# Pair-dot write-out and read-back split per half-chunk: `dots` on two partition ranges, a per-half DRAM scratch, per-half semaphores

A Trainium2 kernel in raw Bass, reviewed for correctness before it was run.

## The reference

~~~python
import numpy as np
import jax
import jax.numpy as jnp
def _softmax(x, axis=-1):
    return jax.nn.softmax(x, axis=axis)
def _gelu(x):
    return jax.nn.gelu(x, approximate=True)
def _silu(x):
    return jax.nn.silu(x)
def _sigmoid(x):
    return jax.nn.sigmoid(x)
def _layernorm(x, axis=-1, eps=1e-05):
    m = jnp.mean(x, axis=axis, keepdims=True)
    v = jnp.var(x, axis=axis, keepdims=True)
    return (x - m) / jnp.sqrt(v + eps)
def _scatter_add(tgt, idx, src, axis=0):
    return tgt.at[idx].add(src)
def _segment_sum(src, seg, n):
    return jax.ops.segment_sum(src, seg, n)
kernel_name = 'mk_rec_standalone_d1_rec_r8_645f4d'
def setup_inputs(seed: int=0):
    np.random.seed(seed)
    _w = jnp.asarray
    def _rec_inputs():
        import jax
        import jax.numpy as jnp
        _rk = jax.random.key(seed)
        r_dense_x = 8.7408e-05 + 1.0001 * jax.random.normal(jax.random.fold_in(_rk, 1), (512, 13), jnp.float32)
        r_sparse_x = jnp.stack([jax.random.randint(jax.random.fold_in(jax.random.fold_in(_rk, 2), 0), (512,), 0, 49999, jnp.int32), jax.random.randint(jax.random.fold_in(jax.random.fold_in(_rk, 2), 1), (512,), 0, 6250, jnp.int32), jax.random.randint(jax.random.fold_in(jax.random.fold_in(_rk, 2), 2), (512,), 0, 6250, jnp.int32), jax.random.randint(jax.random.fold_in(jax.random.fold_in(_rk, 2), 3), (512,), 0, 49998, jnp.int32), jax.random.randint(jax.random.fold_in(jax.random.fold_in(_rk, 2), 4), (512,), 1, 49999, jnp.int32), jax.random.randint(jax.random.fold_in(jax.random.fold_in(_rk, 2), 5), (512,), 1, 6250, jnp.int32), jax.random.randint(jax.random.fold_in(jax.random.fold_in(_rk, 2), 6), (512,), 0, 49995, jnp.int32), jax.random.randint(jax.random.fold_in(jax.random.fold_in(_rk, 2), 7), (512,), 1, 6250, jnp.int32), jax.random.randint(jax.random.fold_in(jax.random.fold_in(_rk, 2), 8), (512,), 0, 6250, jnp.int32), jax.random.randint(jax.random.fold_in(jax.random.fold_in(_rk, 2), 9), (512,), 3, 49999, jnp.int32), jax.random.randint(jax.random.fold_in(jax.random.fold_in(_rk, 2), 10), (512,), 2, 49998, jnp.int32), jax.random.randint(jax.random.fold_in(jax.random.fold_in(_rk, 2), 11), (512,), 0, 49997, jnp.int32), jax.random.randint(jax.random.fold_in(jax.random.fold_in(_rk, 2), 12), (512,), 0, 6250, jnp.int32), jax.random.randint(jax.random.fold_in(jax.random.fold_in(_rk, 2), 13), (512,), 0, 49999, jnp.int32), jax.random.randint(jax.random.fold_in(jax.random.fold_in(_rk, 2), 14), (512,), 1, 49994, jnp.int32), jax.random.randint(jax.random.fold_in(jax.random.fold_in(_rk, 2), 15), (512,), 2, 6250, jnp.int32), jax.random.randint(jax.random.fold_in(jax.random.fold_in(_rk, 2), 16), (512,), 1, 6250, jnp.int32), jax.random.randint(jax.random.fold_in(jax.random.fold_in(_rk, 2), 17), (512,), 0, 6250, jnp.int32), jax.random.randint(jax.random.fold_in(jax.random.fold_in(_rk, 2), 18), (512,), 1, 6250, jnp.int32), jax.random.randint(jax.random.fold_in(jax.random.fold_in(_rk, 2), 19), (512,), 0, 49998, jnp.int32), jax.random.randint(jax.random.fold_in(jax.random.fold_in(_rk, 2), 20), (512,), 1, 6250, jnp.int32), jax.random.randint(jax.random.fold_in(jax.random.fold_in(_rk, 2), 21), (512,), 1, 49997, jnp.int32), jax.random.randint(jax.random.fold_in(jax.random.fold_in(_rk, 2), 22), (512,), 3, 49998, jnp.int32), jax.random.randint(jax.random.fold_in(jax.random.fold_in(_rk, 2), 23), (512,), 2, 6250, jnp.int32), jax.random.randint(jax.random.fold_in(jax.random.fold_in(_rk, 2), 24), (512,), 2, 6250, jnp.int32), jax.random.randint(jax.random.fold_in(jax.random.fold_in(_rk, 2), 25), (512,), 2, 49998, jnp.int32)], axis=1)
        return (r_dense_x, r_sparse_x)
    r_dense_x, r_sparse_x = _rec_inputs()
    def _L0_rec_setup():
        import jax, jax.numpy as jnp
        import numpy as np
        N_FEAT = 27
        LI = np.array([i for i in range(N_FEAT) for j in range(i)])
        LJ = np.array([j for i in range(N_FEAT) for j in range(i)])
        def _mlp(x, Ws, bs):
            for W, b in zip(Ws, bs):
                x = jax.nn.relu(x @ W + b)
            return x
        key = jax.random.key(seed)
        ks = jax.random.split(key, 32)
        B, V, D = (4096, 6250, 128)
        bot = [13, 512, 256, 128]
        top = [479, 1024, 1024, 512, 256, 1]
        inp = {'dense_x': jax.random.normal(ks[0], (B, 13), dtype=jnp.float32), 'sparse_x': jax.random.randint(ks[1], (B, 26), 0, V, dtype=jnp.int64), 'emb': jax.random.normal(ks[2], (26, V, D), dtype=jnp.float32) * 0.01}
        for i in range(3):
            inp[f'bw{i}'] = jax.random.normal(ks[3 + i], (bot[i], bot[i + 1]), dtype=jnp.float32) * (1.0 / np.sqrt(bot[i]))
            inp[f'bb{i}'] = jnp.zeros((bot[i + 1],), dtype=jnp.float32)
        for i in range(5):
            inp[f'tw{i}'] = jax.random.normal(ks[8 + i], (top[i], top[i + 1]), dtype=jnp.float32) * (1.0 / np.sqrt(top[i]))
            inp[f'tb{i}'] = jnp.zeros((top[i + 1],), dtype=jnp.float32)
        return inp
    _L0_rec_all = _L0_rec_setup()
    _L0_rec_in = {k: v for k, v in _L0_rec_all.items() if k in ('emb', 'bw0', 'bb0', 'bw1', 'bb1', 'bw2', 'bb2', 'tw0', 'tb0', 'tw1', 'tb1', 'tw2', 'tb2', 'tw3', 'tb3', 'tw4', 'tb4')}
    del _L0_rec_all
    return {'r_dense_x': r_dense_x, 'r_sparse_x': r_sparse_x, 'L0_rec_emb': _L0_rec_in['emb'], 'L0_rec_bw0': _L0_rec_in['bw0'], 'L0_rec_bb0': _L0_rec_in['bb0'], 'L0_rec_bw1': _L0_rec_in['bw1'], 'L0_rec_bb1': _L0_rec_in['bb1'], 'L0_rec_bw2': _L0_rec_in['bw2'], 'L0_rec_bb2': _L0_rec_in['bb2'], 'L0_rec_tw0': _L0_rec_in['tw0'], 'L0_rec_tb0': _L0_rec_in['tb0'], 'L0_rec_tw1': _L0_rec_in['tw1'], 'L0_rec_tb1': _L0_rec_in['tb1'], 'L0_rec_tw2': _L0_rec_in['tw2'], 'L0_rec_tb2': _L0_rec_in['tb2'], 'L0_rec_tw3': _L0_rec_in['tw3'], 'L0_rec_tb3': _L0_rec_in['tb3'], 'L0_rec_tw4': _L0_rec_in['tw4'], 'L0_rec_tb4': _L0_rec_in['tb4']}
def reference(r_dense_x, r_sparse_x, L0_rec_emb, L0_rec_bw0, L0_rec_bb0, L0_rec_bw1, L0_rec_bb1, L0_rec_bw2, L0_rec_bb2, L0_rec_tw0, L0_rec_tb0, L0_rec_tw1, L0_rec_tb1, L0_rec_tw2, L0_rec_tb2, L0_rec_tw3, L0_rec_tb3, L0_rec_tw4, L0_rec_tb4):
    import jax
    import jax.numpy as jnp
    def _L0_rec_ref(dense_x, sparse_x, emb, bw0, bb0, bw1, bb1, bw2, bb2, tw0, tb0, tw1, tb1, tw2, tb2, tw3, tb3, tw4, tb4):
        import jax, jax.numpy as jnp
        import numpy as np
        N_FEAT = 27
        LI = np.array([i for i in range(N_FEAT) for j in range(i)])
        LJ = np.array([j for i in range(N_FEAT) for j in range(i)])
        def _mlp(x, Ws, bs):
            for W, b in zip(Ws, bs):
                x = jax.nn.relu(x @ W + b)
            return x
        B = dense_x.shape[0]
        bot_out = _mlp(dense_x, [bw0, bw1, bw2], [bb0, bb1, bb2])
        gathered = jnp.take_along_axis(emb[None, :, :, :], sparse_x.T[None, :, :, None].astype(jnp.int32) * 0, 0) if False else jnp.stack([emb[t][sparse_x[:, t]] for t in range(emb.shape[0])], axis=1)
        features = jnp.concatenate([bot_out[:, None, :], gathered], axis=1)
        Z = jnp.einsum('bnd,bmd->bnm', features, features)
        interact = Z[:, LI, LJ]
        x = jnp.concatenate([bot_out, interact], axis=1)
        return _mlp(x, [tw0, tw1, tw2, tw3, tw4], [tb0, tb1, tb2, tb3, tb4])
    y = _L0_rec_ref(r_dense_x, r_sparse_x, L0_rec_emb, L0_rec_bw0, L0_rec_bb0, L0_rec_bw1, L0_rec_bb1, L0_rec_bw2, L0_rec_bb2, L0_rec_tw0, L0_rec_tb0, L0_rec_tw1, L0_rec_tb1, L0_rec_tw2, L0_rec_tb2, L0_rec_tw3, L0_rec_tb3, L0_rec_tw4, L0_rec_tb4)
    return y
_drawn_inputs = setup_inputs
def setup_inputs(seed=0):
    import zlib
    import numpy as np
    out = dict(_drawn_inputs(seed))
    spreads = {'L0_rec_bb0': (0.0, 0.282),
     'L0_rec_bb1': (0.0, 0.268),
     'L0_rec_bb2': (0.0, 0.1),
     'L0_rec_tb0': (0.0, 0.1),
     'L0_rec_tb1': (0.0, 0.1),
     'L0_rec_tb2': (0.0, 0.1),
     'L0_rec_tb3': (0.0, 0.1)}
    factors = {'L0_rec_emb': 4.327}
    for name, (base, spread) in spreads.items():
        noise = np.random.default_rng([zlib.crc32(name.encode()), seed]).standard_normal(out[name].shape)
        drawn = base * np.exp(spread * noise) if base else spread * noise
        out[name] = jnp.asarray(drawn.astype(out[name].dtype))
    for name, factor in factors.items():
        out[name] = (out[name] * factor).astype(out[name].dtype)
    return out
~~~

## The kernel before

This version passed the check below.

~~~python
from contextlib import ExitStack
import numpy as np
import concourse.bass as bass
from concourse import mybir
from concourse.alu_op_type import AluOpType as ALU
F32 = mybir.dt.float32
F32R = mybir.dt.float32r
I32 = mybir.dt.int32
U32 = mybir.dt.uint32
ACT = mybir.ActivationFunctionType
P = 128
BATCH, DENSE = 512, 13
CHUNKS = BATCH // P
TABLES, VOCAB, DIM = 26, 6250, 128
FEATS = TABLES + 1
QUAD = 32
HALVES = 2
HALF = P // HALVES
PER_GATHER = P // HALF
GATHERS = TABLES // PER_GATHER
LOT = 4
LOTS = -(-GATHERS // LOT)
QUADS = P // QUAD
GROUPS = HALF // QUADS
BANKS = 4
BANK_GROUPS = GROUPS // BANKS
HOPS = (FEATS - 1) // 2
PAIR_TILES = 3
TILE_FEATS = FEATS // PAIR_TILES
PAIR_ROWS = TILE_FEATS * HOPS
COLS = FEATS - 1
FIRST_ROWS = 16
B0, B1, B2 = 512, 256, 128
T0, T1, T2, T3 = 1024, 1024, 512, 256
NB = 512
SMALL = 8
def pair_order():
    tiles = []
    for i in range(PAIR_TILES):
        for p in range(PAIR_ROWS):
            n, h = i * TILE_FEATS + p // HOPS, p % HOPS
            if n == FEATS - 1:
                a, b = n, HOPS + h
            elif n + h + 1 < COLS:
                a, b = n + h + 1, n
            else:
                a, b = n + 1, n + h + 1 - COLS
            tiles.append((a, b))
    return tiles
def pair_weights(w, bias):
    out = np.zeros((PAIR_TILES, P, w.shape[1]), w.dtype)
    for at, (a, b) in enumerate(pair_order()):
        out[at // PAIR_ROWS, at % PAIR_ROWS] = w[DIM + a * (a - 1) // 2 + b]
    out[PAIR_TILES - 1, PAIR_ROWS] = bias
    return out
def by_partition(w):
    k, n = w.shape
    return np.ascontiguousarray(w.reshape(k // P, P, n).transpose(1, 0, 2).reshape(P, k // P * n))
def flat(ap, offset, dims):
    return bass.AP(tensor=ap.tensor, offset=offset, ap=dims)
def after(eng, sem, count):
    if count > 0:
        eng.wait_ge(sem, count)
def rec_kernel(nc, x_turned, sparse, emb, bw, small, w0_bot, w0_pairs, w1, w2, w3_in, top_rows, scratch, out):
    with ExitStack() as ctx:
        def sb(name, shape, dt=F32, scope=ctx):
            return scope.enter_context(nc.sbuf_tensor(name, shape, dt))
        def sem(name):
            return ctx.enter_context(nc.semaphore(name))
        w0h = sb("w0h", [P, PAIR_TILES, T0], F32R)
        w1h = sb("w1h", [P, T0 // P, T1], F32R)
        w2h = sb("w2h", [P, T1 // P, T2], F32R)
        with ExitStack() as early:
            w0r = sb("w0r", [P, PAIR_TILES, T0], F32, early)
            w1r = sb("w1r", [P, T0 // P, T1], F32, early)
            w2r = sb("w2r", [P, T1 // P, T2], F32, early)
        w0l = sb("w0l", [P, PAIR_TILES, T0], F32R)
        w1l = sb("w1l", [P, T0 // P, T1], F32R)
        w2l = sb("w2l", [P, T1 // P, T2], F32R)
        bot_part = sb("bot_part", [P, CHUNKS - 1, T0])
        w3 = sb("w3", [P, T2 // P, T3])
        small_in = sb("small_in", [P, SMALL])
        c0, c1, c2, bias4 = small_in[:, 0:4], small_in[:, 4:6], small_in[:, 6:7], small_in[:, 7:8]
        ident = sb("ident", [P, P])
        botT = sb("botT", [P, BATCH])
        rows = sb("rows", [P, HALVES * GATHERS, DIM])
        featT = sb("featT", [P, HALVES, HALF, QUAD])
        pairs = sb("pairs", [P, PAIR_TILES, P])
        index = sb("index", [P, CHUNKS, HALVES * GATHERS], U32)
        with ExitStack() as early:
            index_raw = sb("index_raw", [P, CHUNKS, HALVES * GATHERS], I32, early)
            index_tmp = sb("index_tmp", [P, CHUNKS, HALVES * GATHERS], F32, early)
            index_base = sb("index_base", [P, CHUNKS, HALVES * GATHERS], I32, early)
            x0T = sb("x0T", [DENSE, BATCH], F32, early)
            v0 = sb("v0", [DENSE, B0], F32, early)
            v1 = sb("v1", [P, B0 // P, B1], F32, early)
            v2 = sb("v2", [P, B1 // P, B2], F32, early)
            h0T = sb("h0T", [P, B0 // P, BATCH], F32, early)
            h1T = sb("h1T", [P, B1 // P, BATCH], F32, early)
        dots = sb("dots", [FEATS, COLS, P])
        y2T = sb("y2T", [P, T2 // P, P])
        top = sb("top", [P, T1 + T2 + 2 * T3])
        bias1, bias2 = top[:, 0:T1], top[:, T1:T1 + T2]
        bias3, w4 = top[:, T1 + T2:T1 + T2 + T3], top[:, T1 + T2 + T3:]
        with ExitStack() as early:
            botTh = sb("botTh", [P, BATCH], F32R, early)
            botTl = sb("botTl", [P, BATCH], F32R, early)
        y_evac = sb("y_evac", [P, 2, NB])
        with ExitStack() as early:
            wbh = sb("wbh", [P, T0], F32R, early)
            wbr = sb("wbr", [P, T0], F32, early)
        with ExitStack() as early:
            sb("wbh_again", [P, T0], F32R, early)
            wbl = sb("wbl", [P, T0], F32R, early)
        y_split = sb("y_split", [P, 2, 2, NB], F32R)
        yh, yl = y_split[:, :, 0, :], y_split[:, :, 1, :]
        xh = sb("xh", [P, PAIR_TILES, P], F32R)
        xl = sb("xl", [P, PAIR_TILES, P], F32R)
        y3 = y_evac[:, 1, 0:T3]
        y4 = sb("y4", [P, 2])
        def banks(name, n=1):
            return ctx.enter_context(nc.psum_tensor(name, [P, n * NB], F32))[:]
        acc = [banks("acc0"), banks("acc1")]
        turned = [banks("turned0"), banks("turned1")]
        feat = banks("feat", BANKS)
        def feat_bank(j):
            return feat[:, j * NB:(j + 1) * NB]
        bottom_banks = acc + [feat_bank(2), feat_bank(3)]
        s_sparse, s_dense, s_small, s_w3, s_top, s_one = map(
            sem, ("sparse_in", "dense_in", "small_in", "w3_in", "top_rows_in", "ones_set"))
        s_v = [sem(f"bottom_weights{i}_in") for i in range(3)]
        s_base, s_ident0, s_ident, s_chain, s_index, s_pad = map(
            sem, ("index_base_set", "ident_zero", "ident_set", "index_chain", "index_ready", "pad_set"))
        s_wh, s_wl = sem("weight_hi"), sem("weight_lo")
        s_l0b, s_h0, s_l1b, s_h1, s_l2b, s_bot = map(
            sem, ("bot0_done", "h0_ready", "bot1_done", "h1_ready", "bot2_done", "botT_ready"))
        s_gather = [sem(f"gathered{j}") for j in range(HALVES * LOTS)]
        s_ft, s_fa, s_fd, s_fb = map(sem, ("lot_turned", "lot_copied_act", "lot_copied_dve", "bot_feature_copied"))
        s_z, s_za, s_zd = map(sem, ("dots_done", "dots_copied_act", "dots_copied_dve"))
        s_scr0, s_scr1 = map(sem, ("scratch_first_written", "scratch_rest_written"))
        s_pin = [sem(f"pairs{i}_in") for i in range(PAIR_TILES)]
        s_bh, s_bl, s_pre, s_prea, s_pred = map(
            sem, ("bot_hi", "bot_lo", "bot_part_done", "bot_part_copied_act", "bot_part_copied_dve"))
        s_xhp, s_xlp = map(sem, ("pairs_hi", "pairs_lo"))
        s_l = [sem(f"layer{i}_done") for i in range(4)]
        s_e = [sem(f"layer{i}_copied") for i in range(3)]
        s_t = [sem(f"layer{i}_turned") for i in range(3)]
        s_yh = [sem(f"layer{i}_hi") for i in range(2)]
        s_yl = [sem(f"layer{i}_lo") for i in range(2)]
        s_y2, s_y3, s_sum, s_y4, s_out = map(
            sem, ("y2T_ready", "layer3_copied", "layer4_summed", "out_ready", "out_written"))
        def two(w, k):
            return w[:, k:k + 2, :].rearrange("p k n -> p (k n)")
        pieces, sources = [(wbr[:], wbh[:], wbl[:])], [w0_bot]
        for i in range(PAIR_TILES):
            pieces.append((w0r[:, i, :], w0h[:, i, :], w0l[:, i, :]))
            sources.append(w0_pairs[i])
        for k in range(T0 // P):
            pieces.append((w1r[:, k, :], w1h[:, k, :], w1l[:, k, :]))
            sources.append(w1[k * P:(k + 1) * P, :])
        UPPER = len(pieces)
        for k in range(0, T1 // P, 2):
            pieces.append((two(w2r, k), two(w2h, k), two(w2l, k)))
            sources.append(w2[:, k * T2:(k + 2) * T2])
        total = len(pieces)
        s_piece = [sem(f"weights{n}_in") for n in range(total)]
        PARTS = 2 * (CHUNKS - 1)
        FIRST_PARTS = 4
        part_banks = [turned[0], turned[1], feat_bank(2), feat_bank(3), turned[0], turned[1]]
        def bot_part_out(eng, copy, g, done):
            eng.wait_ge(s_pre, g + 1)
            copy(bot_part[:, g // 2, g % 2 * NB:(g % 2 + 1) * NB], part_banks[g]).then_inc(done, 1)
        def layer2_bank(c, half):
            return acc[half] if c == CHUNKS - 1 else acc[0]
        def layer3_bank(c):
            return feat_bank(0) if c == CHUNKS - 1 else acc[1]
        def lot_size(j):
            return min(LOT, GATHERS - LOT * j)
        def lot_out(h, j):
            n = PER_GATHER * lot_size(j)
            at = 1 + PER_GATHER * LOT * j
            return (featT[:, h, :, at:at + n].rearrange("d b n -> d n b"),
                    feat_bank(j)[:, 0:n * HALF].rearrange("d (n b) -> d n b", b=HALF))
        GROUP_COLS = NB // BANK_GROUPS
        def dot_quadrant(h, q):
            at = h * HALF + q * GROUPS
            block_ = feat[QUAD * q:QUAD * q + FEATS, :].rearrange("n (g c) -> n c g", c=GROUP_COLS)
            return dots[:, :, at:at + GROUPS], block_[:, q * FEATS:q * FEATS + COLS, :]
        block = ctx.enter_context(nc.Block())
        @block.sync
        def _(sp):
            sp.dma_start(index_raw[:], sparse).then_inc(s_sparse, 16)
            sp.dma_start(x0T[:], x_turned).then_inc(s_dense, 16)
            sp.dma_start(v0[:], bw[0]).then_inc(s_v[0], 16)
            def load_piece(n):
                sp.dma_start(pieces[n][0], sources[n]).then_inc(s_piece[n], 16)
            sp.dma_start(v1[:], bw[1]).then_inc(s_v[1], 16)
            sp.dma_start(v2[:], bw[2]).then_inc(s_v[2], 16)
            for n in range(UPPER):
                load_piece(n)
            sp.wait_ge(s_bot, 1)
            for n in range(UPPER, total):
                load_piece(n)
            def scratch_out(c):
                sp.wait_ge(s_za, HALVES * (c + 1))
                sp.wait_ge(s_zd, HALVES * (c + 1))
                for i in range(PAIR_TILES):
                    after(sp, s_pin[i], (16 if i < PAIR_TILES - 1 else 32) * c)
                sp.dma_start(scratch[0:FIRST_ROWS], dots[0:FIRST_ROWS]).then_inc(s_scr0, 16)
                sp.dma_start(scratch[FIRST_ROWS:], dots[FIRST_ROWS:]).then_inc(s_scr1, 16)
            def pairs_of(n, feats):
                return flat(scratch, (n * (COLS + 1) + 1) * P, [[(COLS + 1) * P, feats], [P, HOPS], [1, P]])
            def pairs_back(c):
                after(sp, s_xlp, PAIR_TILES * c)
                if c == 0:
                    sp.wait_ge(s_one, 1)
                sp.wait_ge(s_scr0, 16 * (c + 1))
                sp.dma_start(pairs[0:PAIR_ROWS, 0, :], pairs_of(0, TILE_FEATS)).then_inc(s_pin[0], 16)
                sp.wait_ge(s_scr1, 16 * (c + 1))
                sp.dma_start(pairs[0:PAIR_ROWS, 1, :], pairs_of(TILE_FEATS, TILE_FEATS)).then_inc(s_pin[1], 16)
                sp.dma_start(pairs[0:PAIR_ROWS - HOPS, 2, :],
                             pairs_of(2 * TILE_FEATS, TILE_FEATS - 1)).then_inc(s_pin[2], 16)
                sp.dma_start(pairs[PAIR_ROWS - HOPS:PAIR_ROWS, 2, :],
                             flat(scratch, ((FEATS - 1) * COLS + HOPS) * P, [[P, HOPS], [1, P]])).then_inc(s_pin[2], 16)
            def write_out(c):
                sp.wait_ge(s_y4, c + 1)
                sp.dma_start(out[c * P:(c + 1) * P, :], y4[:, 1:2]).then_inc(s_out, 16)
            for c in range(CHUNKS):
                scratch_out(c)
                pairs_back(c)
                if c == 0:
                    sp.dma_start(top[:], flat(top_rows, 0, [[0, P], [1, T1 + T2 + 2 * T3]])).then_inc(s_top, 16)
                    sp.dma_start(w3[:], w3_in).then_inc(s_w3, 16)
                else:
                    write_out(c - 1)
            write_out(CHUNKS - 1)
            sp.wait_ge(s_out, 16 * CHUNKS)
        @block.gpsimd
        def _(pool):
            for t in range(PER_GATHER):
                pool.iota(index_base[t * HALF:(t + 1) * HALF], pattern=[[0, CHUNKS * HALVES], [PER_GATHER * VOCAB, GATHERS]],
                          base=t * VOCAB, channel_multiplier=0).then_inc(s_base, 1)
            pool.wait_ge(s_base, PER_GATHER)
            pool.memset(ident[:], 0.0).then_inc(s_ident0, 1)
            pool.wait_ge(s_ident0, 1)
            pool.affine_select(out=ident[:], in_=ident[:], compare_op=ALU.not_equal, fill=1.0, base=0,
                               pattern=[[-1, P]], channel_multiplier=1).then_inc(s_ident, 1)
            table = emb.rearrange("t v d -> (t v) d")
            def gather_lot(c, h, j):
                after(pool, s_ft, HALVES * LOTS * (c - 1) + LOTS * h + j + 1)
                for g in range(LOT * j, LOT * j + lot_size(j)):
                    i = h * GATHERS + g
                    pool.indirect_dma_start(
                        rows[:, i, :], None, table,
                        bass.IndirectOffsetOnAxis(ap=index[:, c, i:i + 1], axis=0)).then_inc(s_gather[LOTS * h + j], 16)
            pool.wait_ge(s_index, 1)
            for c in range(CHUNKS):
                for h in range(HALVES):
                    for j in range(LOTS):
                        gather_lot(c, h, j)
        @block.scalar
        def _(act):
            act.dma_start(small_in[:], small).then_inc(s_small, 16)
            def weight_hi(n):
                raw, hi, _ = pieces[n]
                act.wait_ge(s_piece[n], 16)
                nc.scalar.copy(hi, raw).then_inc(s_wh, 1)
            def feature_lot(c, h, j):
                act.wait_ge(s_ft, LOTS * (HALVES * c + h) + j + 1)
                nc.scalar.copy(*lot_out(h, j)).then_inc(s_fa, 1)
            def dots_out(c, h):
                after(act, s_scr0, 16 * c)
                after(act, s_scr1, 16 * c)
                act.wait_ge(s_z, HALVES * c + h + 1)
                nc.scalar.copy(*dot_quadrant(h, 0))
                nc.scalar.copy(*dot_quadrant(h, 1)).then_inc(s_za, 1)
            def split_hi(layer, c, half):
                act.wait_ge(s_t[layer], 2 * c + half + 1)
                nc.scalar.activation(yh[:, half, :], turned[half][:], ACT.Relu).then_inc(s_yh[layer], 1)
            def pairs_hi(c, i):
                act.wait_ge(s_pin[i], (16 if i < PAIR_TILES - 1 else 32) * (c + 1))
                after(act, s_l[0], 2 * c)
                nc.scalar.copy(xh[0:PAIR_ROWS + 1, i, :], pairs[0:PAIR_ROWS + 1, i, :]).then_inc(s_xhp, 1)
            def layer2_out(c, half):
                act.wait_ge(s_t[2], 2 * c + half + 1)
                nc.scalar.activation(y2T[:, 2 * half:2 * half + 2, :].rearrange("p k b -> p (k b)"),
                                     turned[half][:, 0:T2 // 2], ACT.Relu).then_inc(s_y2, 1)
            def bottom0(o):
                act.wait_ge(s_l0b, o + 1)
                nc.scalar.activation(h0T[:, o, :], bottom_banks[o][:], ACT.Relu,
                                     bias=c0[:, o:o + 1]).then_inc(s_h0, 1)
            def bottom1(o):
                act.wait_ge(s_l1b, o + 1)
                nc.scalar.activation(h1T[:, o, :], turned[o][:], ACT.Relu, bias=c1[:, o:o + 1]).then_inc(s_h1, 1)
            def bottom2():
                act.wait_ge(s_l2b, 1)
                nc.scalar.activation(botT[:], acc[0][:], ACT.Relu, bias=c2).then_inc(s_bot, 1)
                act.wait_ge(s_bot, 1)
                nc.scalar.copy(botTh[:], botT[:]).then_inc(s_bh, 1)
            act.wait_ge(s_small, 16)
            for o in range(B0 // P):
                bottom0(o)
            act.wait_ge(s_pad, 1)
            for n in range(0, 2):
                weight_hi(n)
            feature_lot(0, 0, 0)
            for n in range(2, 4):
                weight_hi(n)
            for o in range(B1 // P):
                bottom1(o)
            weight_hi(4)
            bottom2()
            feature_lot(0, 0, 2)
            for n in range(5, 7):
                weight_hi(n)
            dots_out(0, 0)
            weight_hi(7)
            bot_part_out(act, nc.scalar.copy, 0, s_prea)
            weight_hi(8)
            bot_part_out(act, nc.scalar.copy, 2, s_prea)
            feature_lot(0, 1, 0)
            weight_hi(9)
            bot_part_out(act, nc.scalar.copy, 4, s_prea)
            weight_hi(10)
            feature_lot(0, 1, 2)
            weight_hi(11)
            dots_out(0, 1)
            def chunk(c):
                end = c == CHUNKS - 1
                if c == 0:
                    for n in range(UPPER, total):
                        weight_hi(n)
                if not end:
                    feature_lot(c + 1, 0, 0)
                for i in range(PAIR_TILES):
                    pairs_hi(c, i)
                split_hi(0, c, 0)
                split_hi(0, c, 1)
                if not end:
                    feature_lot(c + 1, 0, 2)
                    dots_out(c + 1, 0)
                    feature_lot(c + 1, 1, 0)
                split_hi(1, c, 0)
                if not end:
                    feature_lot(c + 1, 1, 2)
                split_hi(1, c, 1)
                if not end:
                    dots_out(c + 1, 1)
                layer2_out(c, 0)
                layer2_out(c, 1)
            for c in range(CHUNKS):
                chunk(c)
        @block.vector
        def _(dve):
            nc.vector.memset(pairs[96:P, :, :], 1.0).then_inc(s_one, 1)
            raw, tmp = index_raw[:], index_tmp[:]
            dve.wait_ge(s_sparse, 16)
            nc.vector.tensor_scalar(tmp, raw, 0.0, float(VOCAB), ALU.is_lt, ALU.mult).then_inc(s_chain, 1)
            dve.wait_ge(s_chain, 1)
            nc.vector.tensor_tensor(tmp, tmp, raw, ALU.add).then_inc(s_chain, 1)
            dve.wait_ge(s_chain, 2)
            nc.vector.tensor_scalar(tmp, tmp, 0.0, float(VOCAB - 1), ALU.max, ALU.min).then_inc(s_chain, 1)
            dve.wait_ge(s_base, PER_GATHER)
            dve.wait_ge(s_chain, 3)
            nc.vector.tensor_tensor(index[:], tmp, index_base[:], ALU.add).then_inc(s_index, 1)
            nc.vector.memset(featT[:, :, :, FEATS:QUAD], 0.0).then_inc(s_pad, 1)
            def weight_lo(n):
                raw_, hi, lo = pieces[n]
                dve.wait_ge(s_wh, n + 1)
                nc.vector.tensor_tensor(lo, raw_, hi.bitcast(F32), ALU.subtract).then_inc(s_wl, 1)
            def feature_lot(c, h, j):
                dve.wait_ge(s_ft, LOTS * (HALVES * c + h) + j + 1)
                nc.vector.tensor_copy(*lot_out(h, j)).then_inc(s_fd, 1)
            def bot_feature(c, h):
                dve.wait_ge(s_bot, 1)
                at = c * P + h * HALF
                nc.vector.tensor_copy(featT[:, h, :, 0].rearrange("d (g s) -> d s g", s=QUADS),
                                      botT[:, at:at + HALF].rearrange("d (s g) -> d s g", s=QUADS)).then_inc(s_fb, 1)
            def dots_out(c, h):
                after(dve, s_scr0, 16 * c)
                after(dve, s_scr1, 16 * c)
                dve.wait_ge(s_z, HALVES * c + h + 1)
                nc.vector.tensor_copy(*dot_quadrant(h, 2))
                nc.vector.tensor_copy(*dot_quadrant(h, 3)).then_inc(s_zd, 1)
            def pairs_lo(c):
                for i in range(PAIR_TILES):
                    dve.wait_ge(s_xhp, PAIR_TILES * c + i + 1)
                    nc.vector.tensor_tensor(xl[0:PAIR_ROWS + 1, i, :], pairs[0:PAIR_ROWS + 1, i, :],
                                            xh[0:PAIR_ROWS + 1, i, :].bitcast(F32),
                                            ALU.subtract).then_inc(s_xlp, 1)
            def copy_out(layer, c, half):
                if layer == 2:
                    dve.wait_ge(s_l[2], 2 * c + half + 1)
                    cols = slice(half * T2 // 2, (half + 1) * T2 // 2)
                    nc.vector.tensor_tensor(y_evac[:, 0, cols], layer2_bank(c, half)[:, cols], bias2[:, cols],
                                            ALU.add).then_inc(s_e[2], 1)
                    return
                dve.wait_ge(s_l[layer], 2 * c + half + 1)
                if layer == 0 and c > 0:
                    ins = nc.vector.tensor_tensor(y_evac[:, half, :], acc[half][:],
                                                  bot_part[:, c - 1, half * NB:(half + 1) * NB], ALU.add)
                elif layer == 0:
                    ins = nc.vector.tensor_copy(y_evac[:, half, :], acc[half][:])
                else:
                    ins = nc.vector.tensor_tensor(y_evac[:, half, :], acc[half][:],
                                                  bias1[:, half * NB:(half + 1) * NB], ALU.add)
                ins.then_inc(s_e[layer], 1)
            def split_lo(layer, c, half):
                dve.wait_ge(s_yh[layer], 2 * c + half + 1)
                nc.vector.scalar_tensor_tensor(out=yl[:, half, :], in0=turned[half][:], scalar=0.0,
                                               in1=yh[:, half, :].bitcast(F32), op0=ALU.max,
                                               op1=ALU.subtract).then_inc(s_yl[layer], 1)
            def layer4(c):
                dve.wait_ge(s_l[3], c + 1)
                nc.vector.tensor_tensor(y3, layer3_bank(c)[:, 0:T3], bias3, ALU.add).then_inc(s_y3, 1)
                dve.wait_ge(s_y3, c + 1)
                nc.vector.scalar_tensor_tensor(out=y3, in0=y3, scalar=0.0, in1=w4, op0=ALU.max,
                                               op1=ALU.mult, accum_out=y4[:, 0:1]).then_inc(s_sum, 1)
                dve.wait_ge(s_sum, c + 1)
                after(dve, s_out, 16 * c)
                nc.vector.tensor_scalar(y4[:, 1:2], y4[:, 0:1], bias4, 0.0, ALU.add, ALU.max).then_inc(s_y4, 1)
            for n in range(0, 2):
                weight_lo(n)
            feature_lot(0, 0, 1)
            for n in range(2, 4):
                weight_lo(n)
            dve.wait_ge(s_bh, 1)
            nc.vector.tensor_tensor(botTl[:], botT[:], botTh[:].bitcast(F32), ALU.subtract).then_inc(s_bl, 1)
            bot_feature(0, 0)
            bot_feature(0, 1)
            feature_lot(0, 0, 3)
            for n in range(4, 7):
                weight_lo(n)
            dots_out(0, 0)
            weight_lo(7)
            bot_part_out(dve, nc.vector.tensor_copy, 1, s_pred)
            weight_lo(8)
            bot_part_out(dve, nc.vector.tensor_copy, 3, s_pred)
            feature_lot(0, 1, 1)
            weight_lo(9)
            bot_part_out(dve, nc.vector.tensor_copy, 5, s_pred)
            weight_lo(10)
            feature_lot(0, 1, 3)
            weight_lo(11)
            dots_out(0, 1)
            def chunk(c):
                end = c == CHUNKS - 1
                if c == 0:
                    for n in range(UPPER, total):
                        weight_lo(n)
                pairs_lo(c)
                if c > 0:
                    layer4(c - 1)
                copy_out(0, c, 0)
                split_lo(0, c, 0)
                copy_out(0, c, 1)
                if not end:
                    feature_lot(c + 1, 0, 1)
                split_lo(0, c, 1)
                if c == 0:
                    dve.wait_ge(s_top, 16)
                if not end:
                    bot_feature(c + 1, 0)
                    feature_lot(c + 1, 0, 3)
                    dots_out(c + 1, 0)
                copy_out(1, c, 0)
                split_lo(1, c, 0)
                if not end:
                    feature_lot(c + 1, 1, 1)
                    bot_feature(c + 1, 1)
                copy_out(1, c, 1)
                if not end:
                    feature_lot(c + 1, 1, 3)
                split_lo(1, c, 1)
                if not end:
                    dots_out(c + 1, 1)
                copy_out(2, c, 0)
                copy_out(2, c, 1)
            for c in range(CHUNKS):
                chunk(c)
            layer4(CHUNKS - 1)
        @block.tensor
        def _(pe):
            def turn_lot(c, h, j):
                half = HALVES * c + h
                pe.wait_ge(s_gather[LOTS * h + j], 16 * lot_size(j) * (c + 1))
                if j == 0:
                    after(pe, s_za, half)
                    after(pe, s_zd, half)
                for i in range(lot_size(j)):
                    ins = nc.tensor.transpose(feat_bank(j)[:, i * P:(i + 1) * P],
                                              rows[:, h * GATHERS + LOT * j + i, :], ident[:])
                ins.then_inc(s_ft, 1)
            def dots_of(c, h):
                half = HALVES * c + h
                pe.wait_ge(s_fa, 2 * half + 2)
                pe.wait_ge(s_fd, 2 * half + 2)
                pe.wait_ge(s_fb, half + 1)
                for g in range(GROUPS):
                    for q in range(QUADS):
                        sample = featT[:, h, QUADS * g + q, 0:FEATS]
                        at = g * GROUP_COLS + q * FEATS
                        ins = nc.tensor.matmul(feat[QUAD * q:QUAD * q + FEATS, at:at + FEATS], sample, sample,
                                               start=True, stop=True)
                ins.then_inc(s_z, 1)
            def product(dst, ah, al, wh, wl, first, end, lo_ready=None):
                nc.tensor.matmul(dst, ah, wh, start=first, stop=False)
                nc.tensor.matmul(dst, ah, wl, start=False, stop=False)
                if lo_ready is not None:
                    pe.wait_ge(*lo_ready)
                return nc.tensor.matmul(dst, al, wh, start=False, stop=end)
            def bot_times_w0(dst, c, half):
                at, cols = slice(c * P, (c + 1) * P), slice(half * NB, (half + 1) * NB)
                return product(dst[:], botTh[:, at], botTl[:, at], wbh[:, cols], wbl[:, cols], True, c > 0)
            def bot_parts(gs):
                for g in gs:
                    if g == 2:
                        pe.wait_ge(s_za, 1)
                        pe.wait_ge(s_zd, 1)
                    if g == FIRST_PARTS:
                        pe.wait_ge(s_prea, 1)
                        pe.wait_ge(s_pred, 1)
                    bot_times_w0(part_banks[g], g // 2 + 1, g % 2).then_inc(s_pre, 1)
            def layer0(c, half, k, end=False):
                if (half, k) == (1, 0):
                    after(pe, s_y3, c)
                if half == 0:
                    pe.wait_ge(s_xhp, PAIR_TILES * c + k + 1)
                lo_ready = (s_xlp, PAIR_TILES * c + k + 1) if half == 0 else None
                n = PAIR_ROWS + (k == PAIR_TILES - 1)
                cols = slice(half * NB, (half + 1) * NB)
                ins = product(acc[half][:], xh[0:n, k, :], xl[0:n, k, :], w0h[0:n, k, cols], w0l[0:n, k, cols],
                              k == 0 and c > 0, end, lo_ready)
                if end:
                    ins.then_inc(s_l[0], 1)
            def upper(layer, half, k, lo_ready=None):
                wh, wl, dst = (w1h, w1l, acc[half]) if layer == 1 else (w2h, w2l, acc[0])
                cols = slice(half * NB, (half + 1) * NB)
                src, at = k // 4, slice((k % 4) * P, (k % 4 + 1) * P)
                ins = product(dst[:], yh[:, src, at], yl[:, src, at], wh[:, k, cols], wl[:, k, cols],
                              k == 0, k == T0 // P - 1, lo_ready)
                if k == T0 // P - 1:
                    ins.then_inc(s_l[layer], layer)
            def layer2_half(c, half, k, lo_ready=None):
                cols = slice(half * T2 // 2, (half + 1) * T2 // 2)
                src, at = k // 4, slice((k % 4) * P, (k % 4 + 1) * P)
                ins = product(layer2_bank(c, half)[:, cols], yh[:, src, at], yl[:, src, at],
                              w2h[:, k, cols], w2l[:, k, cols], k == 0, k == T1 // P - 1, lo_ready)
                if k == T1 // P - 1:
                    ins.then_inc(s_l[2], 1)
            def turn(layer, c, half):
                pe.wait_ge(s_e[layer], 2 * c + half + 1)
                if layer == 0 and c == 0 and half == 0:
                    pe.wait_ge(s_prea, PARTS // 2)
                    pe.wait_ge(s_pred, PARTS // 2)
                elif layer == 0 and half == 0:
                    after(pe, s_y2, 2 * c)
                for i in range(NB // P):
                    ins = nc.tensor.transpose(turned[half][:, i * P:(i + 1) * P],
                                              y_evac[:, half, i * P:(i + 1) * P], ident[:])
                ins.then_inc(s_t[layer], 1)
            def hi_ready(layer, c, half):
                pe.wait_ge(s_yh[layer], 2 * c + half + 1)
                return s_yl[layer], 2 * c + half + 1
            def turn2(c, half):
                pe.wait_ge(s_e[2], 2 * c + half + 1)
                for i in range(2):
                    at = (2 * half + i) * P
                    ins = nc.tensor.transpose(turned[half][:, i * P:(i + 1) * P],
                                              y_evac[:, 0, at:at + P], ident[:])
                ins.then_inc(s_t[2], 1)
            def layer2_in_halves(c):
                layer2_half(c, 0, 0, hi_ready(1, c, 0))
                layer2_half(c, 0, 1)
                turn(1, c, 1)
                for half in range(2):
                    for k in range(2 - 2 * half, 4):
                        layer2_half(c, half, k)
                for half in range(2):
                    for k in range(4, 8):
                        layer2_half(c, half, k, hi_ready(1, c, 1) if (half, k) == (0, 4) else None)
                turn2(c, 0)
                turn2(c, 1)
            def layer3(c):
                for k in range(T2 // P):
                    pe.wait_ge(s_y2, 2 * c + k // 2 + 1)
                    ins = nc.tensor.matmul(layer3_bank(c)[:, 0:T3], y2T[:, k, :], w3[:, k, :],
                                           start=(k == 0), stop=(k == T2 // P - 1))
                ins.then_inc(s_l[3], 1)
            pe.wait_ge(s_dense, 16)
            pe.wait_ge(s_v[0], 16)
            for o in range(B0 // P):
                nc.tensor.matmul(bottom_banks[o][:], v0[:, o * P:(o + 1) * P], x0T[:], start=True,
                                 stop=True).then_inc(s_l0b, 1)
            pe.wait_ge(s_v[1], 16)
            for k in range(B0 // P):
                if k == 2:
                    pe.wait_ge(s_ident, 1)
                    pe.wait_ge(s_h0, B0 // P)
                    turn_lot(0, 0, 0)
                pe.wait_ge(s_h0, k + 1)
                for o in range(B1 // P):
                    ins = nc.tensor.matmul(turned[o][:], v1[:, k, o * P:(o + 1) * P], h0T[:, k, :],
                                           start=(k == 0), stop=(k == B0 // P - 1))
                    if k == B0 // P - 1:
                        ins.then_inc(s_l1b, 1)
            turn_lot(0, 0, 1)
            pe.wait_ge(s_v[2], 16)
            for k in range(B1 // P):
                pe.wait_ge(s_h1, k + 1)
                ins = nc.tensor.matmul(acc[0][:], v2[:, k, :], h1T[:, k, :], start=(k == 0),
                                       stop=(k == B1 // P - 1))
            ins.then_inc(s_l2b, 1)
            turn_lot(0, 0, 2)
            turn_lot(0, 0, 3)
            dots_of(0, 0)
            pe.wait_ge(s_wl, 1)
            pe.wait_ge(s_bh, 1)
            pe.wait_ge(s_bl, 1)
            bot_parts(range(0, FIRST_PARTS))
            for half in range(2):
                bot_times_w0(acc[half], 0, half)
            bot_parts(range(FIRST_PARTS, PARTS))
            pe.wait_ge(s_prea, 2)
            pe.wait_ge(s_pred, 2)
            for j in range(LOTS):
                turn_lot(0, 1, j)
            dots_of(0, 1)
            def chunk(c):
                first = c == 0
                end = c == CHUNKS - 1
                if not end:
                    turn_lot(c + 1, 0, 0)
                if first:
                    pe.wait_ge(s_wl, UPPER)
                layer0(c, 0, 0)
                layer0(c, 0, 1)
                layer0(c, 0, 2, end=True)
                layer0(c, 1, 0)
                layer0(c, 1, 1)
                turn(0, c, 0)
                layer0(c, 1, 2, end=True)
                if not end:
                    turn_lot(c + 1, 0, 1)
                upper(1, 0, 0, hi_ready(0, c, 0))
                upper(1, 0, 1)
                turn(0, c, 1)
                upper(1, 0, 2)
                upper(1, 0, 3)
                if not end:
                    turn_lot(c + 1, 0, 2)
                upper(1, 1, 0)
                upper(1, 1, 1)
                if not end:
                    turn_lot(c + 1, 0, 3)
                upper(1, 1, 2)
                upper(1, 1, 3)
                upper(1, 0, 4, hi_ready(0, c, 1))
                upper(1, 0, 5)
                if not end:
                    dots_of(c + 1, 0)
                upper(1, 0, 6)
                upper(1, 0, 7)
                if not end:
                    turn_lot(c + 1, 1, 0)
                upper(1, 1, 4)
                upper(1, 1, 5)
                turn(1, c, 0)
                upper(1, 1, 6)
                upper(1, 1, 7)
                if first:
                    pe.wait_ge(s_wl, total)
                    pe.wait_ge(s_w3, 16)
                if end:
                    layer2_in_halves(c)
                else:
                    turn_lot(c + 1, 1, 1)
                    upper(2, 0, 0, hi_ready(1, c, 0))
                    turn(1, c, 1)
                    turn_lot(c + 1, 1, 2)
                    turn_lot(c + 1, 1, 3)
                    upper(2, 0, 1)
                    dots_of(c + 1, 1)
                    upper(2, 0, 2)
                    upper(2, 0, 3)
                    upper(2, 0, 4, hi_ready(1, c, 1))
                    upper(2, 0, 5)
                    upper(2, 0, 6)
                    upper(2, 0, 7)
                    turn2(c, 0)
                    turn2(c, 1)
                layer3(c)
            for c in range(CHUNKS):
                chunk(c)
def kernel(**inputs):
    import concourse.bacc as bacc
    from concourse.bass_utils import run_bass_kernel_spmd as run
    nc = bacc.Bacc("TRN2", target_bir_lowering=False, num_devices=1)
    bw = [np.ascontiguousarray(inputs["L0_rec_bw%d" % i]) for i in range(3)]
    bb = [np.ascontiguousarray(inputs["L0_rec_bb%d" % i]) for i in range(3)]
    tw = [np.ascontiguousarray(inputs["L0_rec_tw%d" % i]) for i in range(5)]
    tb = [np.ascontiguousarray(inputs["L0_rec_tb%d" % i]) for i in range(5)]
    sparse = np.ascontiguousarray(inputs["r_sparse_x"])
    small = np.zeros((P, SMALL), np.float32)
    for at, column in ((0, bb[0]), (4, bb[1]), (6, bb[2])):
        small[:, at:at + column.size // P] = column.reshape(-1, P).T
    small[:, SMALL - 1] = tb[4][0]
    arrays = {
        "in_x_turned": np.ascontiguousarray(np.asarray(inputs["r_dense_x"]).T),
        "in_sparse": np.ascontiguousarray(
            sparse.reshape(CHUNKS, HALVES, QUADS, GROUPS, GATHERS, PER_GATHER).transpose(5, 3, 2, 0, 1, 4)
            .reshape(P, CHUNKS * HALVES * GATHERS)),
        "in_emb": np.ascontiguousarray(inputs["L0_rec_emb"]),
        "in_bw0": bw[0], "in_bw1": by_partition(bw[1]), "in_bw2": by_partition(bw[2]),
        "in_small": small,
        "in_w0_bot": np.ascontiguousarray(tw[0][0:DIM]), "in_w0_pairs": pair_weights(tw[0], tb[0]),
        "in_w1": tw[1], "in_w2": by_partition(tw[2]), "in_w3": by_partition(tw[3]),
        "in_top_rows": np.concatenate([tb[1], tb[2], tb[3], tw[4][:, 0]]),
    }
    aps = {}
    for name, a in arrays.items():
        aps[name] = nc.dram_tensor(name, a.shape, mybir.dt.from_np(a.dtype), kind="ExternalInput").ap()
    scratch = nc.dram_tensor("pair_scratch", (FEATS, COLS, P), F32, kind="Internal").ap()
    out = nc.dram_tensor("out_y", (BATCH, 1), F32, kind="ExternalOutput").ap()
    rec_kernel(nc, aps["in_x_turned"], aps["in_sparse"], aps["in_emb"], [aps["in_bw%d" % i] for i in range(3)],
               aps["in_small"], aps["in_w0_bot"], aps["in_w0_pairs"], aps["in_w1"], aps["in_w2"], aps["in_w3"],
               aps["in_top_rows"], scratch, out)
    result = run(nc, [arrays], core_ids=[0])
    return result.results[0]["out_y"]
~~~

## The change

Each chunk's pairwise dot products go from PSUM to `dots`, out to a DRAM scratch, and back into `pairs` with one pair per partition. Previously both 64-sample halves had to be copied before that round trip began. Now half 0 occupies partitions 0..26 of `dots` and half 1 partitions 64..90. Each half has its own scratch plane and its own `s_scr0`, `s_scr1` and `s_pin`, so the first half's transfers overlap the second half's matmuls and `dots` takes half as many bytes per partition.

~~~diff
--- before.py
+++ after.py
@@ -96,9 +96,9 @@
             v1 = sb("v1", [P, B0 // P, B1], F32, early)
             v2 = sb("v2", [P, B1 // P, B2], F32, early)
             h0T = sb("h0T", [P, B0 // P, BATCH], F32, early)
             h1T = sb("h1T", [P, B1 // P, BATCH], F32, early)
-        dots = sb("dots", [FEATS, COLS, P])
+        dots = sb("dots", [P, COLS, HALF])
         y2T = sb("y2T", [P, T2 // P, P])
         top = sb("top", [P, T1 + T2 + 2 * T3])
         bias1, bias2 = top[:, 0:T1], top[:, T1:T1 + T2]
         bias3, w4 = top[:, T1 + T2:T1 + T2 + T3], top[:, T1 + T2 + T3:]
@@ -136,10 +136,11 @@
             sem, ("bot0_done", "h0_ready", "bot1_done", "h1_ready", "bot2_done", "botT_ready"))
         s_gather = [sem(f"gathered{j}") for j in range(HALVES * LOTS)]
         s_ft, s_fa, s_fd, s_fb = map(sem, ("lot_turned", "lot_copied_act", "lot_copied_dve", "bot_feature_copied"))
         s_z, s_za, s_zd = map(sem, ("dots_done", "dots_copied_act", "dots_copied_dve"))
-        s_scr0, s_scr1 = map(sem, ("scratch_first_written", "scratch_rest_written"))
-        s_pin = [sem(f"pairs{i}_in") for i in range(PAIR_TILES)]
+        s_scr0 = [sem(f"scratch{h}_first_written") for h in range(HALVES)]
+        s_scr1 = [sem(f"scratch{h}_rest_written") for h in range(HALVES)]
+        s_pin = [[sem(f"half{h}_pairs{i}_in") for i in range(PAIR_TILES)] for h in range(HALVES)]
         s_bh, s_bl, s_pre, s_prea, s_pred = map(
             sem, ("bot_hi", "bot_lo", "bot_part_done", "bot_part_copied_act", "bot_part_copied_dve"))
         s_xhp, s_xlp = map(sem, ("pairs_hi", "pairs_lo"))
         s_l = [sem(f"layer{i}_done") for i in range(4)]
@@ -182,11 +183,11 @@
             return (featT[:, h, :, at:at + n].rearrange("d b n -> d n b"),
                     feat_bank(j)[:, 0:n * HALF].rearrange("d (n b) -> d n b", b=HALF))
         GROUP_COLS = NB // BANK_GROUPS
         def dot_quadrant(h, q):
-            at = h * HALF + q * GROUPS
+            at = q * GROUPS
             block_ = feat[QUAD * q:QUAD * q + FEATS, :].rearrange("n (g c) -> n c g", c=GROUP_COLS)
-            return dots[:, :, at:at + GROUPS], block_[:, q * FEATS:q * FEATS + COLS, :]
+            return dots[HALF * h:HALF * h + FEATS, :, at:at + GROUPS], block_[:, q * FEATS:q * FEATS + COLS, :]
         block = ctx.enter_context(nc.Block())
         @block.sync
         def _(sp):
             sp.dma_start(index_raw[:], sparse).then_inc(s_sparse, 16)
@@ -200,35 +201,41 @@
                 load_piece(n)
             sp.wait_ge(s_bot, 1)
             for n in range(UPPER, total):
                 load_piece(n)
-            def scratch_out(c):
-                sp.wait_ge(s_za, HALVES * (c + 1))
-                sp.wait_ge(s_zd, HALVES * (c + 1))
+            def scratch_out(c, h):
+                sp.wait_ge(s_za, HALVES * c + h + 1)
+                sp.wait_ge(s_zd, HALVES * c + h + 1)
                 for i in range(PAIR_TILES):
-                    after(sp, s_pin[i], (16 if i < PAIR_TILES - 1 else 32) * c)
-                sp.dma_start(scratch[0:FIRST_ROWS], dots[0:FIRST_ROWS]).then_inc(s_scr0, 16)
-                sp.dma_start(scratch[FIRST_ROWS:], dots[FIRST_ROWS:]).then_inc(s_scr1, 16)
-            def pairs_of(n, feats):
-                return flat(scratch, (n * (COLS + 1) + 1) * P, [[(COLS + 1) * P, feats], [P, HOPS], [1, P]])
-            def pairs_back(c):
+                    after(sp, s_pin[h][i], (16 if i < PAIR_TILES - 1 else 32) * c)
+                low, mid = HALF * h, HALF * h + FIRST_ROWS
+                sp.dma_start(scratch[h, 0:FIRST_ROWS], dots[low:mid]).then_inc(s_scr0[h], 16)
+                sp.dma_start(scratch[h, FIRST_ROWS:], dots[mid:low + FEATS]).then_inc(s_scr1[h], 16)
+            def pairs_of(h, n, feats):
+                return flat(scratch, (h * FEATS * COLS + n * (COLS + 1) + 1) * HALF,
+                            [[(COLS + 1) * HALF, feats], [HALF, HOPS], [1, HALF]])
+            def pairs_back(c, h):
+                half = slice(h * HALF, (h + 1) * HALF)
                 after(sp, s_xlp, PAIR_TILES * c)
-                if c == 0:
+                if (c, h) == (0, 0):
                     sp.wait_ge(s_one, 1)
-                sp.wait_ge(s_scr0, 16 * (c + 1))
-                sp.dma_start(pairs[0:PAIR_ROWS, 0, :], pairs_of(0, TILE_FEATS)).then_inc(s_pin[0], 16)
-                sp.wait_ge(s_scr1, 16 * (c + 1))
-                sp.dma_start(pairs[0:PAIR_ROWS, 1, :], pairs_of(TILE_FEATS, TILE_FEATS)).then_inc(s_pin[1], 16)
-                sp.dma_start(pairs[0:PAIR_ROWS - HOPS, 2, :],
-                             pairs_of(2 * TILE_FEATS, TILE_FEATS - 1)).then_inc(s_pin[2], 16)
-                sp.dma_start(pairs[PAIR_ROWS - HOPS:PAIR_ROWS, 2, :],
-                             flat(scratch, ((FEATS - 1) * COLS + HOPS) * P, [[P, HOPS], [1, P]])).then_inc(s_pin[2], 16)
+                sp.wait_ge(s_scr0[h], 16 * (c + 1))
+                sp.dma_start(pairs[0:PAIR_ROWS, 0, half], pairs_of(h, 0, TILE_FEATS)).then_inc(s_pin[h][0], 16)
+                sp.wait_ge(s_scr1[h], 16 * (c + 1))
+                sp.dma_start(pairs[0:PAIR_ROWS, 1, half],
+                             pairs_of(h, TILE_FEATS, TILE_FEATS)).then_inc(s_pin[h][1], 16)
+                sp.dma_start(pairs[0:PAIR_ROWS - HOPS, 2, half],
+                             pairs_of(h, 2 * TILE_FEATS, TILE_FEATS - 1)).then_inc(s_pin[h][2], 16)
+                sp.dma_start(pairs[PAIR_ROWS - HOPS:PAIR_ROWS, 2, half],
+                             flat(scratch, (h * FEATS * COLS + (FEATS - 1) * COLS + HOPS) * HALF,
+                                  [[HALF, HOPS], [1, HALF]])).then_inc(s_pin[h][2], 16)
             def write_out(c):
                 sp.wait_ge(s_y4, c + 1)
                 sp.dma_start(out[c * P:(c + 1) * P, :], y4[:, 1:2]).then_inc(s_out, 16)
             for c in range(CHUNKS):
-                scratch_out(c)
-                pairs_back(c)
+                for h in range(HALVES):
+                    scratch_out(c, h)
+                    pairs_back(c, h)
                 if c == 0:
                     sp.dma_start(top[:], flat(top_rows, 0, [[0, P], [1, T1 + T2 + 2 * T3]])).then_inc(s_top, 16)
                     sp.dma_start(w3[:], w3_in).then_inc(s_w3, 16)
                 else:
@@ -268,18 +275,19 @@
             def feature_lot(c, h, j):
                 act.wait_ge(s_ft, LOTS * (HALVES * c + h) + j + 1)
                 nc.scalar.copy(*lot_out(h, j)).then_inc(s_fa, 1)
             def dots_out(c, h):
-                after(act, s_scr0, 16 * c)
-                after(act, s_scr1, 16 * c)
+                after(act, s_scr0[h], 16 * c)
+                after(act, s_scr1[h], 16 * c)
                 act.wait_ge(s_z, HALVES * c + h + 1)
                 nc.scalar.copy(*dot_quadrant(h, 0))
                 nc.scalar.copy(*dot_quadrant(h, 1)).then_inc(s_za, 1)
             def split_hi(layer, c, half):
                 act.wait_ge(s_t[layer], 2 * c + half + 1)
                 nc.scalar.activation(yh[:, half, :], turned[half][:], ACT.Relu).then_inc(s_yh[layer], 1)
             def pairs_hi(c, i):
-                act.wait_ge(s_pin[i], (16 if i < PAIR_TILES - 1 else 32) * (c + 1))
+                for h in range(HALVES):
+                    act.wait_ge(s_pin[h][i], (16 if i < PAIR_TILES - 1 else 32) * (c + 1))
                 after(act, s_l[0], 2 * c)
                 nc.scalar.copy(xh[0:PAIR_ROWS + 1, i, :], pairs[0:PAIR_ROWS + 1, i, :]).then_inc(s_xhp, 1)
             def layer2_out(c, half):
                 act.wait_ge(s_t[2], 2 * c + half + 1)
@@ -376,10 +384,10 @@
                 at = c * P + h * HALF
                 nc.vector.tensor_copy(featT[:, h, :, 0].rearrange("d (g s) -> d s g", s=QUADS),
                                       botT[:, at:at + HALF].rearrange("d (s g) -> d s g", s=QUADS)).then_inc(s_fb, 1)
             def dots_out(c, h):
-                after(dve, s_scr0, 16 * c)
-                after(dve, s_scr1, 16 * c)
+                after(dve, s_scr0[h], 16 * c)
+                after(dve, s_scr1[h], 16 * c)
                 dve.wait_ge(s_z, HALVES * c + h + 1)
                 nc.vector.tensor_copy(*dot_quadrant(h, 2))
                 nc.vector.tensor_copy(*dot_quadrant(h, 3)).then_inc(s_zd, 1)
             def pairs_lo(c):
@@ -719,9 +727,9 @@
     }
     aps = {}
     for name, a in arrays.items():
         aps[name] = nc.dram_tensor(name, a.shape, mybir.dt.from_np(a.dtype), kind="ExternalInput").ap()
-    scratch = nc.dram_tensor("pair_scratch", (FEATS, COLS, P), F32, kind="Internal").ap()
+    scratch = nc.dram_tensor("pair_scratch", (HALVES, FEATS, COLS, HALF), F32, kind="Internal").ap()
     out = nc.dram_tensor("out_y", (BATCH, 1), F32, kind="ExternalOutput").ap()
     rec_kernel(nc, aps["in_x_turned"], aps["in_sparse"], aps["in_emb"], [aps["in_bw%d" % i] for i in range(3)],
                aps["in_small"], aps["in_w0_bot"], aps["in_w0_pairs"], aps["in_w1"], aps["in_w2"], aps["in_w3"],
                aps["in_top_rows"], scratch, out)
~~~

## The check

The check is the build for the chip, then a run in the instruction-level simulator with its race detector on. The run must end, and the outputs must be finite and agree with the reference within bounds. The ways it can end:

A. it passes
B. a data race: two accesses to the same memory (SBUF, PSUM or DRAM) that nothing orders, a PSUM bank conflict among them
C. a semaphore race: a wait that different increments can meet, or an increment or clear that is not ordered with a wait and can change what the wait sees
D. deadlock or hang: instructions wait on each other for ever, whether the build finds the cycle, the simulator stops, or the run times out
E. NaN or inf turns up in an output or on the way
F. wrong values: finite, but they differ from the reference by more than the check allows
G. a read of memory that was never written or still holds another tile's data, or an access out of bounds
H. the build refuses the kernel: no space, an operand or instruction that the hardware rules do not allow, or a check of the builder such as low-precision accumulation
I. the chip stops the program with an error

## The review, before the run

**Scratch handshake.** `scratch_out(c, h)` waits for `s_za` and `s_zd` at `HALVES * c + h + 1`. `dots_out` runs in the order (0,0), (0,1), (1,0), and so on, with one increment per call, so that value means this half is copied. Overwriting `scratch[h]` waits for `s_pin[h][i]` at 16c, or 32c for the tile with two DMAs. Refilling `dots` waits for `s_scr0[h]` and `s_scr1[h]` at 16c. All are safe.

**`pairs`.** Refill waits for `s_xlp` at 3c. `pairs_lo` waits for `s_xhp`, so the ACT read is covered as well. `pairs_hi` waits for both halves. `s_one` is waited for once, and SP program order covers h = 1.

**Deadlock.** `pairs_back(c, 0)` now stands before `scratch_out(c, 1)`. It needs `pairs_lo(c-1)`, which precedes `dots_out(c, ·)` on DVE. There is no cycle.

**Indices.** The largest flat element row for `pairs_of` is 25·27+1+12 = 688 of 702. Tile 0 reaches 8·27+13 = 229, which is row 8 and below 16, so `s_scr0[h]` suffices. The bases `h * FEATS * COLS * HALF` are right. Start partitions 0 and 64 with 27 rows are legal. Five semaphores are added, for about 90 in total.

**SBUF layout (least trust).** Tensors after the closed `early` scope reuse its bytes, so every later address depends on the size of `dots`. Bytes per partition, from the start of that scope:

- Early: the index tensors 0–1248, `x0T` to 3296, `v0` to 5344, `v1` to 9440, `v2` to 10464, `h0T` 10464–18656, `h1T` 18656–22752.
- Before: `dots` (26·128·4 = 13312), `y2T` to 15360, `top` to 23552, `botTh`/`botTl` 23552–27648, `wbh` from 27648. Everything from `botTh` on lay above `h1T`.
- After: `dots` (26·64·4 = 6656), `y2T` to 8704, `top` to 16896, `botTh` to 18944, `botTl` to 20992, `wbh` 20992–25088, `wbr`/`wbl` 25088–29184.

The new overlaps are these:

- `dots`, `y2T` and `top` over dead early tensors: written after `s_z` or later, safe.
- `botTh` over `h0T`/`h1T`: ACT writes it after `s_l2b`, when PE has finished its reads. `botTl` follows `s_bh`. Both are safe.
- `wbh` over `h1T[:, 1, :]` (20704–22752): they share 20992–22752, which is 1760 bytes, or columns 0..439 of `wbh`. This is not safe.

ACT runs `weight_hi(0)`, which writes `wbh`, before `bottom1(1)`, which writes `h1T[:, 1, :]`. DVE reads `wbh` in `weight_lo(0)` after `dve.wait_ge(s_wh, n + 1)`. Nothing orders that read before ACT's `h1T` write. `bottom1` waits only for `s_l1b`. PE reaches that through `s_dense`, `s_v`, `s_h0`, `s_ident` and `s_gather[0]`. The DVE events behind those waits, and behind ACT's `s_pad`, all precede `weight_lo(0)`. `s_wl` is first awaited by PE after `dots_of(0, 0)`. As the Trainium skill's "Trainium Architecture — The Big Picture" says, engines run in parallel and synchronize only through semaphores, so this is an unordered DVE read against an ACT write.

The values are lost too. Even if `weight_lo(0)` reads in time, `bot_times_w0` later multiplies by `wbh` columns holding ReLU activations instead of weights. The race detector should object earlier, at `bottom1(1)`.

**Uninitialised reads.** None found; partitions 27..63 and 91..127 of `dots` are never read. The numerics of the split are otherwise unchanged.

A 5%, B 77%, C 1%, D 1%, E 1%, F 11%, G 3%, H 1%, I 0%

Forecast: B

## The result

The version failed with a data race.

~~~text
RaceCondition: Single-core race (core 0)
WRITE(h1T) without proper synchronization with prior op READ(wbh) which is DVE instruction #7, but this WRITE is only synchronized with DVE instructions through #6.
Prior Instruction I-771 : DVE TensorTensor wait:S[weight_hi]>=1 out=[dt.float32r@wbl_set:[[1024, 128], [1, 1024]]] in=[dt.float32@wbr_set:[[1024, 128], [1, 1024]], dt.float32@wbh_set:[[1024, 128], [1, 1024]]] op=AluOpType.subtract  update:S[weight_lo]++1
Current Instruction I-563 : ACT Activation wait:S[bot1_done]>=2 out=[dt.float32@h1T_set+512:[[1024, 128], [1, 512]]] in=[dt.float32@turned1_set:[[512, 128], [1, 512]], dt.float32@small_in_set+5:[[8, 128], [1, 1]], 1, 0] func=ActivationFunctionType.Relu  update:S[h1_ready]++1
~~~

## The repair

A later version passed the same check. Against the failing version:

~~~diff
--- before.py
+++ after.py
@@ -87,16 +87,16 @@
         featT = sb("featT", [P, HALVES, HALF, QUAD])
         pairs = sb("pairs", [P, PAIR_TILES, P])
         index = sb("index", [P, CHUNKS, HALVES * GATHERS], U32)
+        x0T = sb("x0T", [DENSE, BATCH])
+        h1T = sb("h1T", [P, B1 // P, BATCH])
         with ExitStack() as early:
             index_raw = sb("index_raw", [P, CHUNKS, HALVES * GATHERS], I32, early)
             index_tmp = sb("index_tmp", [P, CHUNKS, HALVES * GATHERS], F32, early)
             index_base = sb("index_base", [P, CHUNKS, HALVES * GATHERS], I32, early)
-            x0T = sb("x0T", [DENSE, BATCH], F32, early)
             v0 = sb("v0", [DENSE, B0], F32, early)
             v1 = sb("v1", [P, B0 // P, B1], F32, early)
             v2 = sb("v2", [P, B1 // P, B2], F32, early)
             h0T = sb("h0T", [P, B0 // P, BATCH], F32, early)
-            h1T = sb("h1T", [P, B1 // P, BATCH], F32, early)
         dots = sb("dots", [P, COLS, HALF])
         y2T = sb("y2T", [P, T2 // P, P])
         top = sb("top", [P, T1 + T2 + 2 * T3])
~~~

## Which parts matter

Each of these was run through the same check:

- only the part of the repair at lines 90 to 90 (from `with ExitStack() as early:`) of the failing version: was refused by the build ("ValueError: Tensor name 'x0T' already used (TensorDebugInfo(tensor_name='x0T', format='NC', shape=VecI64([13, 512]))) /   line 735, in kernel: rec_kernel(nc, aps["in_x_turned"], aps["in_sparse"], aps["in_emb"], [aps["in_bw%d" % i] for i in range(3)], /   line 96, in rec_kernel: x0T = sb("x0T", [DENSE, BATCH], F32, early)")
- the repair without its part at lines 94 to 94 (from `x0T = sb("x0T", [DENSE, BATCH], F32, early)`) of the failing version: was refused by the build ("ValueError: Tensor name 'x0T' already used (TensorDebugInfo(tensor_name='x0T', format='NC', shape=VecI64([13, 512]))) /   line 734, in kernel: rec_kernel(nc, aps["in_x_turned"], aps["in_sparse"], aps["in_emb"], [aps["in_bw%d" % i] for i in range(3)], /   line 96, in rec_kernel: x0T = sb("x0T", [DENSE, BATCH], F32, early)")
- the repair without its part at lines 99 to 99 (from `h1T = sb("h1T", [P, B1 // P, BATCH], F32, early)`) of the failing version: was refused by the build ("ValueError: Tensor name 'h1T' already used (TensorDebugInfo(tensor_name='h1T', format='NHC', shape=VecI64([128, 2, 512]))) /   line 734, in kernel: rec_kernel(nc, aps["in_x_turned"], aps["in_sparse"], aps["in_emb"], [aps["in_bw%d" % i] for i in range(3)], /   line 100, in rec_kernel: h1T = sb("h1T", [P, B1 // P, BATCH], F32, early)")

## Why

The fault is the size of `dots`, through the allocator. `dots = sb("dots", [P, COLS, HALF])` takes 26·64·4 = 6656 bytes per partition, where `[FEATS, COLS, P]` took 13312. The tensors allocated after the closed `early` scope reuse its bytes. `wbh`, which is stacked above `y2T`, `top` and `y_evac`, therefore moved down by 6656 bytes.

Counted from the start of that scope, `h1T` occupies 18656–22752. Before the change `wbh` began at 27648, which is 4896 bytes above the end of `h1T`. After it, `wbh` begins at 6656 + 2048 + 8192 + 4096 = 20992, which is 1760 bytes below that end. `h1T[:, 1, :]` covers 20704–22752, so its columns 72..511 lie on columns 0..439 of `wbh`.

Both tensors are live at once. On ACT, `weight_hi(0)` writes `wbh` before `bottom1(1)` writes `h1T[:, 1, :]`. On DVE, `weight_lo(0)` reads `wbh` after `s_wh`. `bottom1(1)` waits for `act.wait_ge(s_l1b, o + 1)`, which is the printed `S[bot1_done]>=2`. Nothing in that chain waits for `s_wl`.

The DVE count agrees. In code order DVE issues the `pairs` memset, three `index_tmp` operations, the `index` add, the `featT` memset with `s_pad`, and then `weight_lo(0)` as the seventh. ACT waits for `s_pad`, so it is synchronised through #6, as the message says. The message prints no addresses; the byte arithmetic comes from the code.

The repair allocates `x0T` and `h1T` outside `early`, before it. `h1T` then keeps its own bytes for the whole kernel, and no later tensor can land on it. This is a cure, because the overlap itself is gone. A wait for `s_wl` before `bottom1(1)` would order the reported pair and still leave the activations in `wbh` when PE multiplies by it (not run).

Moving `h1T` is what removes the reported pair. By arithmetic, with `x0T` left in `early`, the scope ends at `h0T`, 18656, and `wbh` still starts at 20992, clear of it. `botTh` at 16896 would then overlap the last row of `h0T` (16608–18656). That looks ordered, since ACT writes `botTh` after `s_l2b` and PE has read `h0T` by then. With `x0T` moved too, `h0T` ends at 16608 and even that overlap goes. So `x0T` appears not to be needed, but moving `h1T` alone was not run.

The three part runs do not decide this. Each one left a tensor declared twice, and the build refused it with "already used".

The per-half scratch, its flat access patterns, and the split `s_scr0`, `s_scr1` and `s_pin` are untouched by the repair and passed with it, so they have nothing to do with the failure.

## On a chip

By the code it would do harm on a chip: `bottom1(1)` overwrites columns 0..439 of `wbh` before PE reads them in `bot_times_w0`, so those columns would hold ReLU activations in place of weights whatever the timing. Layer 0 would then be wrong where `weight_lo(0)` had read the weights in time; where it read late, `wbl` would be the raw weight minus the activation, which largely offsets the damage, so the result would depend on timing. This rests on the allocation order and engine programs; no chip run or output comparison of the failing version is shown.

## The review in hindsight

The review forecast the right letter and the right pair of accesses. The step that decided it was laying out the tensors after the `early` scope in bytes, before and after, instead of stopping at the rewritten semaphores and indices. That gave "they share 20992–22752, which is 1760 bytes", and the review then asked what orders DVE's `weight_lo(0)` before ACT's write of `h1T[:, 1, :]`.

Its remark that the DVE events behind ACT's waits "all precede `weight_lo(0)`" is what the tool states as synchronised only through #6.

One small gap: its list of new overlaps leaves out `y_evac`, which reuses the bytes of `botTh` and `botTl` at 16896–20992 and so now also lies over the tail of `h0T` and over `h1T`, and `y_split`, which reuses the bytes of `wbh` from 20992 and so lies over the tail of `h1T`. Both are first written in the chunk loop, after PE has finished with `h0T` and `h1T`, so the omission cost nothing; in the repaired version these overlaps are gone. The claim that the values would also be wrong is sound by the code for the case it names, a `weight_lo(0)` that reads in time, but was not run.

## What to carry to other kernels

When a change alters the size of a tensor in a stack of scoped allocations, recompute the address of everything allocated after it, because tensors that the change never names can slide onto live bytes. For each new overlap, ask whether every use of one tensor is over before the first write of the other, following the semaphore chain of every engine that touches either. If the lifetimes truly overlap, give one tensor its own bytes.
